# Layer-normalised cross-attention and Fourier-domain feed-forward layer with residuals

A Trainium2 kernel in raw Bass, and a series of changes to it. Each change is traced through the code, then its result is given.

The kernel splits the weights, keys, values and the feed-forward matrix into high and low parts, and pushes 64 tiles of 128 rows through a software pipeline. Every queue runs the pipeline through `steps`, apart from an early loop for k = -7 to -3 on the gpsimd, scalar and vector queues: Python steps up to k = 7 with b = 0, a `Fori` over the middle batches, and a Python tail. The sync queue loads and stores `rows` in groups of two tiles through eight slots and issues the transposing DMAs. The tensor queue multiplies into PSUM, the scalar and vector queues evacuate, normalise and split, and the gpsimd queue computes residues, row scales and bias additions. Explicit semaphores order the queues against each other; `due` drops waits for counts of zero or less, and each `x_in` and `y_out` semaphore serves one group position of a batch.

## The inputs

The reference program's inputs, by name, type and shape:

~~~text
x: float32 [8, 1024, 512]
ctx_1024: float32 [8, 64, 512]
L0_xattn_Wq: float32 [512, 512]
L0_xattn_bq: float32 [512]
L0_xattn_Wk: float32 [512, 512]
L0_xattn_bk: float32 [512]
L0_xattn_Wv: float32 [512, 512]
L0_xattn_bv: float32 [512]
L0_xattn_Wo: float32 [512, 512]
L0_xattn_bo: float32 [512]
L0_ffn_w_freq_real: float32 [512, 512]
L0_ffn_w_freq_imag: float32 [512, 512]
L0_ffn_bias: float32 [512]
~~~

## The kernel

This version passes the check below.

~~~python
from contextlib import ExitStack
import numpy as np
import concourse.bass as bass
from concourse import mybir
F32 = mybir.dt.float32
F32R = mybir.dt.float32r
F16 = mybir.dt.float16
I32 = mybir.dt.int32
ALU = mybir.AluOpType
ACT = mybir.ActivationFunctionType
AX = mybir.AxisListType
RMAX = bass.bass_isa.ReduceOp.max
P = 128
EPS = 1e-5
HIGH, LOW = 0, 1
PASSES = ((HIGH, HIGH), (HIGH, LOW), (LOW, HIGH))
EXPONENT_BITS = 0x7F800000
LN_GAIN = 10
TOP = 13
P_GAIN = 14
LOAD, STAT1, NORM1, PAIR = -7, -5, -4, -2
VALUES, PROJECT, FORWARD, RESULT = 1, 2, 3, 4
def tables(D):
    a = 2 * (P * np.arange(D // 2 // P)[None, None, :, None] + np.arange(P)[:, None, None, None]) \
        + np.arange(2)[None, :, None, None]
    angle = 2 * np.pi * ((a * np.arange(D // 2)) % D) / D
    return np.stack([np.cos(angle), np.sin(angle)], axis=1).astype(np.float32)
def xattn_ffn_kernel(nc, x, ctx, Wq, bq, Wk, bk, Wv, bv, Wo, bo, w_real, w_imag, bias, cos_sin, identity, out):
    B, S, D = x.shape
    KEYS = ctx.shape[1]
    HEADS = 16
    HD = D // HEADS
    C = D // P
    HALF = D // 2
    PAIRS = HEADS // 2
    HPC = P // HD
    TPB = S // P
    TILES = B * TPB
    TG = 2
    GROUPS = TPB // TG
    VW = 2 * HD + 2
    SCALE = 1.0 / float(np.sqrt(np.float32(HD)))
    assert TPB == 8 and C == 4 and KEYS * 2 == P and B * KEYS == D and B > 2
    x_groups = x.rearrange("b (g p t) f -> (b g) p t f", p=P, t=TG)
    out_groups = out.rearrange("b (g p t) f -> (b g) p t f", p=P, t=TG)
    stack = ExitStack()
    with stack:
        def sb(name, shape, dt, where=stack):
            return where.enter_context(nc.sbuf_tensor(name, shape, dt))
        def ps(name, shape):
            return stack.enter_context(nc.psum_tensor(name, shape, F32))
        def sem(name):
            return stack.enter_context(nc.semaphore(name))
        key_blocks = sb("key_blocks", [P, 2, B, C, HPC * KEYS], F16)
        value_blocks = sb("value_blocks", [P, 2, B, PAIRS, VW], F16)
        WqT = sb("WqT", [P, 2, C, C, P], F16)
        WoT = sb("WoT", [P, 2, C, C, P], F16)
        ffn = sb("ffn", [P, 2, C, D], F16)
        bo_rows = sb("bo_rows", [P, D], F32)
        bias_rows = sb("bias_rows", [P, D], F32)
        ident = sb("ident", [P, P], F32)
        bias_cols = sb("bias_cols", [P, 3, C], F32)
        peaks = sb("peaks", [P, 3, 8], F32)
        powers = sb("powers", [P, 8], F32)
        gains = sb("gains", [P, 3, 8], F32)
        factors = sb("factors", [P, 4], F32)
        minus_half = sb("minus_half", [P, 1], F32)
        wide = sb("wide", [P, C, D], F32)
        early = ExitStack()
        turned = sb("turned", [P, 2, 2, C, D], F32R, early)
        spectra = turned
        trig = sb("trig", [P, 3, 2, 2, 2, HALF], F32R, early)
        odd = sb("odd", [P, 2, HALF], F32, early)
        sums = sb("sums", [P, 2, D], F32, early)
        columns = sb("columns", [P, 2, 2, 2, 2, 2, P], F32R, early)
        raw = sb("raw", [P, 3, C, D], F32, early)
        keys = sb("keys", [P, C, D], F32, early)
        parts = sb("parts", [P, 2, C, D], F16, early)
        bv_rows = sb("bv_rows", [P, D], F32, early)
        early.close()
        q_sum = sb("q_sum", [P, 2, 2, 2 * P], F32)
        q = sb("q", [P, 2, 2, C, 2 * P], F16)
        shifted = sb("shifted", [P, HEADS, KEYS], F32)
        prob = sb("prob", [P, HEADS * KEYS], F32)
        prob_parts = sb("prob_parts", [P, 2, 2, HEADS * KEYS], F16)
        probT = sb("probT", [P, 2, 2, PAIRS, P], F16)
        o_rows = sb("o_rows", [P, 2, D], F32)
        o_parts = sb("o_parts", [P, 2, 2, D], F16)
        oT = sb("oT", [P, 2, 2, C, P], F16)
        n2 = sb("n2", [P, 2, D], F32)
        n2_parts = sb("n2_parts", [P, 2, 2, D], F16)
        n2T = sb("n2T", [P, 2, 2, C, P], F16)
        most = sb("most", [P, 2, HEADS], F32)
        per_sum = sb("per_sum", [P, 2, HEADS], F32)
        stats = sb("stats", [P, 2, 2, 6], F32)
        moments = sb("moments", [P, 2, 4, 2], F32)
        vareps = sb("vareps", [P, 2, 4], F32)
        rstd = sb("rstd", [P, 2, 4], F32)
        rows = sb("rows", [P, 2 * GROUPS, TG, D], F32)
        n1 = sb("n1", [P, 2, D], F32)
        n1_parts = sb("n1_parts", [P, 2, 2, 2, D], F16)
        n1T = sb("n1T", [P, 2, 2, 2, C, P], F16)
        ps_q = ps("ps_q", [P, 2, 2 * P])
        ps_proj = ps("ps_proj", [P, D])
        ps_ffn = ps("ps_ffn", [P, D])
        ps_spare = ps("ps_spare", [P, D])
        ps_s = ps("ps_s", [P, 2, D])
        ps_o = ps("ps_o", [P, PAIRS, P])
        banks = [ps_q[:].rearrange("p a b -> p (a b)"),
                 ps_proj[:], ps_ffn[:], ps_spare[:], ps_s[:, 0, :], ps_s[:, 1, :],
                 ps_o[:, 0:4, :].rearrange("p a b -> p (a b)"), ps_o[:, 4:8, :].rearrange("p a b -> p (a b)")]
        ctx_in, wk_in, wv_in, trig_in, ident_in = map(sem, ("ctx_in", "wk_in", "wv_in", "trig_in", "ident_in"))
        real_in, imag_in, wq_in, wo_in = map(sem, ("real_in", "imag_in", "wq_in", "wo_in"))
        cols_in, bv_in, rows_in = map(sem, ("cols_in", "bv_in", "rows_in"))
        turn_made, key_made, value_made, g_made, a_made = map(sem, ("turn_made", "key_made", "value_made", "g_made", "a_made"))
        turn_hi, turn_lo, key_kept, value_kept = map(sem, ("turn_hi", "turn_lo", "key_kept", "value_kept"))
        trig_hi, trig_lo, trig_neg, cols_hi, cols_lo = map(sem, ("trig_hi", "trig_lo", "trig_neg", "cols_hi", "cols_lo"))
        g_odd, g_sum, g_hi, g_lo, a_odd, a_sum = map(sem, ("g_odd", "g_sum", "g_hi", "g_lo", "a_odd", "a_sum"))
        peak_own, peak_all, gain_ready, chain = map(sem, ("peak_own", "peak_all", "gain_ready", "chain"))
        bound_ready, query_ready = map(sem, ("bound_ready", "query_ready"))
        part_hi, part_lo, weight_turned, keys_spread, values_spread = map(
            sem, ("part_hi", "part_lo", "weight_turned", "keys_spread", "values_spread"))
        filled, ones_set, ffn_hi, ffn_lo = map(sem, ("filled", "ones_set", "ffn_hi", "ffn_lo"))
        bn1, mv1, ve1, rs1, n1_made, n1_hi, n1_lo = map(sem, ("bn1", "mv1", "ve1", "rs1", "n1_made", "n1_hi", "n1_lo"))
        q_made, q_kept, q_hi, q_lo = map(sem, ("q_made", "q_kept", "q_hi", "q_lo"))
        s_made, s_max, s_shifted, p_made, p_hi, p_lo = map(
            sem, ("s_made", "s_max", "s_shifted", "p_made", "p_hi", "p_lo"))
        o_made, o_rec, o_kept, o_hi, o_lo = map(sem, ("o_made", "o_rec", "o_kept", "o_hi", "o_lo"))
        proj_made, xb_made, x2_made, bn2, mv2, ve2, rs2 = map(
            sem, ("proj_made", "xb_made", "x2_made", "bn2", "mv2", "ve2", "rs2"))
        n2_made, n2_hi, n2_lo, ffn_made, x2b_made, y_made = map(
            sem, ("n2_made", "n2_hi", "n2_lo", "ffn_made", "x2b_made", "y_made"))
        x_in, y_out = ([sem(f"{name}_{group}") for group in range(GROUPS)] for name in ("x_in", "y_out"))
        n1_turned, p_turned, o_turned, n2_turned = (
            [sem(f"{name}_{turn}") for turn in range(2)] for name in ("n1_turned", "p_turned", "o_turned", "n2_turned"))
        def due(eng, *waits, alone=False):
            waits = [(semaphore, value) for semaphore, value in waits if not isinstance(value, int) or value > 0]
            if alone and any(not isinstance(value, int) for _, value in waits):
                waits = [(semaphore, value if isinstance(value, int) else eng.to_reg(value)) for semaphore, value in waits]
                eng.wait_ge(waits[0][0], 1)
            for semaphore, value in waits:
                eng.wait_ge(semaphore, value)
        def steps(eng, step, first=LOAD):
            for k in range(first, TPB):
                step(0, k)
            with eng.Fori(1, B - 1) as b:
                for k in range(TPB):
                    step(b, k)
            for k in range(TPB * (B - 1), TILES + RESULT):
                step(0, k)
        def on(b, k):
            return not isinstance(b, int) or 0 <= k < TILES
        def at(b, k):
            return b * TPB + k
        def slot_of(b, group):
            return ((b + group // GROUPS) % 2) * GROUPS + group % GROUPS
        def row_tile(b, k):
            return rows[:, slot_of(b, k // TG), k % TG, :]
        PQ, PB, PK, PV, PO, PA, PBIAS = range(7)
        SCORES, PROJ, FFN, QUERY = range(4)
        block = stack.enter_context(nc.Block())
        def rounds(b, t, each=TPB):
            return b * (each // 2) + t // 2
        @block.sync
        def _(sp):
            weight_rows = "(r p) f -> p r f"
            spectrum_rows = "(c p a) o -> a p c o"
            sp.dma_start(raw[:, 0], ctx.rearrange("b k f -> (b k) f").rearrange(weight_rows, p=P)).then_inc(ctx_in, 16)
            sp.dma_start(ident[:], identity).then_inc(ident_in, 16)
            sp.dma_start(raw[:, 1], Wk.rearrange(weight_rows, p=P)).then_inc(wk_in, 16)
            with nc.allow_non_contiguous_dma(reason="two biases as columns, 4 KB"):
                sp.dma_start(bias_cols[:, 0, :], bq.rearrange("(c p) -> p c", p=P)).then_inc(cols_in, 16)
                sp.dma_start(bias_cols[:, 1, :], bk.rearrange("(c p) -> p c", p=P)).then_inc(cols_in, 16)
            sp.dma_start(wide[:].rearrange("p r n -> p (r n)"), cos_sin).then_inc(trig_in, 16)
            sp.dma_start(raw[:, 2], Wv.rearrange(weight_rows, p=P)).then_inc(wv_in, 16)
            sp.dma_start(bv_rows[:], bv.partition_broadcast(P)).then_inc(bv_in, 16)
            sp.dma_start(bo_rows[:], bo.partition_broadcast(P)).then_inc(rows_in, 16)
            sp.dma_start(bias_rows[:], bias.partition_broadcast(P)).then_inc(rows_in, 16)
            sp.wait_ge(turn_made, C)
            for a in range(2):
                sp.dma_start(raw[:, 0, 2 * a:2 * a + 2, :], w_real.rearrange(spectrum_rows, p=P, a=2)[a]).then_inc(real_in, 16)
            sp.wait_ge(turn_made, 2 * C)
            for a in range(2):
                sp.dma_start(raw[:, 1, 2 * a:2 * a + 2, :], w_imag.rearrange(spectrum_rows, p=P, a=2)[a]).then_inc(imag_in, 16)
            sp.wait_ge(turn_made, 3 * C)
            sp.dma_start(raw[:, 2], Wq.rearrange(weight_rows, p=P)).then_inc(wq_in, 16)
            for n, turned_weight in enumerate((WqT, WoT)):
                sp.wait_ge(part_lo, 3 + n)
                if n == 0:
                    sp.dma_start(raw[:, 2], Wo.rearrange(weight_rows, p=P)).then_inc(wo_in, 16)
                sp.dma_start_transpose(turned_weight[:].rearrange("p a r c o -> p (a r c) o"),
                                       parts[:].rearrange("p a r f -> p (a r f)")).then_inc(weight_turned, 16)
            sp.wait_ge(g_made, 2 * C)
            sp.wait_ge(weight_turned, 32)
            sp.wait_ge(g_hi, 2 * C)
            sp.wait_ge(g_lo, 2 * C)
            def step(b, k):
                if on(b, k - FORWARD):
                    t = k - FORWARD
                    due(sp, (n2_lo, at(b, t) + 1),
                            (ffn_made, at(b, t) - 1), alone=True)
                    sp.dma_start_transpose(n2T[:, t % 2].rearrange("p a c n -> p (a c) n"),
                                           n2_parts[:, t % 2].rearrange("p a f -> p (a f)")).then_inc(n2_turned[t % 2], 16)
                if (k - RESULT) % TG == TG - 1 and on(b, k - RESULT):
                    t = k - RESULT
                    due(sp, (y_made, at(b, t) + 1), alone=True)
                    group = t // TG
                    sp.dma_start(out_groups[b * GROUPS + group],
                                 rows[:, slot_of(b, group)]).then_inc(y_out[group % GROUPS], 16)
                if (k - LOAD) % TG == 0 and on(b, k - LOAD):
                    group = (k - LOAD) // TG
                    due(sp, (y_out[group % GROUPS], (b + group // GROUPS - 1) * 16), alone=True)
                    sp.dma_start(rows[:, slot_of(b, group)],
                                 x_groups[b * GROUPS + group]).then_inc(x_in[group % GROUPS], 16)
                if (k - NORM1) % 2 == 1 and on(b, k - NORM1):
                    t = k - NORM1
                    ring = (t // 2) % 2
                    due(sp, (n1_lo, at(b, t) + 1),
                            (q_made, at(b, t) - 3), alone=True)
                    sp.dma_start_transpose(n1T[:, ring].rearrange("p a t c n -> p (a t c) n"),
                                           n1_parts[:, ring].rearrange("p a t f -> p (a t f)")).then_inc(n1_turned[ring], 16)
                if on(b, k - VALUES):
                    t = k - VALUES
                    due(sp, (o_lo, at(b, t) + 1),
                            (proj_made, at(b, t) - 1), alone=True)
                    sp.dma_start_transpose(oT[:, t % 2].rearrange("p a c n -> p (a c) n"),
                                           o_parts[:, t % 2].rearrange("p a f -> p (a f)")).then_inc(o_turned[t % 2], 16)
                if on(b, k):
                    due(sp, (p_lo, at(b, k) + 1),
                            (o_made, at(b, k) - 1), alone=True)
                    sp.dma_start_transpose(probT[:, k % 2].rearrange("p a g n -> p (a g) n"),
                                           prob_parts[:, k % 2].rearrange("p a f -> p (a f)")).then_inc(p_turned[k % 2], 16)
            steps(sp, step)
            for done in y_out:
                sp.wait_ge(done, B * 16)
        @block.gpsimd
        def _(pool):
            pool.memset(minus_half[:], -0.5).then_inc(filled, 1)
            pool.memset(value_blocks[:].rearrange("p a b g w -> p (a b g w)").bitcast(F32), 0.0).then_inc(filled, 1)
            pool.memset(key_blocks[:].rearrange("p a b c w -> p (a b c w)").bitcast(F32), 0.0).then_inc(filled, 1)
            pool.wait_ge(filled, 3)
            for head in range(2):
                rows_of = slice(head * KEYS, head * KEYS + KEYS)
                pool.memset(value_blocks[rows_of, HIGH, :, :, 2 * HD + head:2 * HD + head + 1], 1.0).then_inc(ones_set, 1)
            pool.wait_ge(ones_set, 2)
            peaks_seen = [0]
            def peak_of_all(col):
                peaks_seen[0] += 1
                pool.wait_ge(peak_own, peaks_seen[0])
                pool.partition_all_reduce(peaks[:, 1, col:col + 1], peaks[:, 0, col:col + 1], P, RMAX).then_inc(peak_all, 1)
            def rest(to, whole, high):
                return pool.tensor_tensor(to, whole, high, ALU.subtract)
            peak_of_all(PBIAS)
            peak_of_all(PK)
            for n in range(4):
                for which in range(2):
                    pool.wait_ge(cols_hi, 2 * n + which + 1)
                    rest(columns[:, n % 2, which, LOW].rearrange("p a c o -> p (a c) o"),
                         raw[:, which].rearrange("p r (o a) -> p r o a", a=2)[:, :, P * (n % 2):P * (n % 2) + P, n // 2],
                         columns[:, n % 2, which, HIGH].rearrange("p a c o -> p (a c) o").bitcast(F32)).then_inc(cols_lo, 1)
                if n < 3:
                    peak_of_all((PV, PQ, PO)[n])
            def deviation(b, t, moments_made, sum_made, done, norm):
                slot = slice(t % 4, t % 4 + 1)
                due(pool, (moments_made, at(b, t) + 1), alone=True)
                pool.tensor_scalar(vareps[:, norm, slot], moments[:, norm, t % 4, 1:2], EPS, 2.0 ** (-2 * LN_GAIN),
                                   ALU.add, ALU.mult).then_inc(sum_made, 1)
                due(pool, (sum_made, at(b, t) + 1), alone=True)
                pool.tensor_tensor(rstd[:, norm, slot], vareps[:, norm, slot], minus_half[:], ALU.pow).then_inc(done, 1)
            def step(b, k):
                if on(b, k - FORWARD):
                    t = k - FORWARD
                    due(pool, (n2_hi, at(b, t) + 1), alone=True)
                    rest(n2_parts[:, t % 2, LOW], n2[:, t % 2], n2_parts[:, t % 2, HIGH]).then_inc(n2_lo, 1)
                if on(b, k - STAT1):
                    deviation(b, k - STAT1, mv1, ve1, rs1, 0)
                if on(b, k - FORWARD):
                    t = k - FORWARD
                    due(pool, (n2_made, at(b, t) + 1), alone=True)
                    row = row_tile(b, t)
                    pool.tensor_tensor(row, row, bias_rows[:], ALU.add).then_inc(x2b_made, 1)
                if on(b, k - NORM1):
                    t = k - NORM1
                    due(pool, (n1_hi, at(b, t) + 1), alone=True)
                    rest(n1_parts[:, (t // 2) % 2, LOW, t % 2], n1[:, t % 2],
                         n1_parts[:, (t // 2) % 2, HIGH, t % 2]).then_inc(n1_lo, 1)
                    if k == NORM1:
                        pool.wait_ge(rows_in, 32)
                    row = row_tile(b, t)
                    pool.tensor_tensor(row, row, bo_rows[:], ALU.add).then_inc(xb_made, 1)
                if on(b, k - PAIR):
                    t = k - PAIR
                    due(pool, (q_hi, at(b, t) + 1), alone=True)
                    half = slice(2 * (t % 2), 2 * (t % 2) + 2)
                    rest(q[:, (t // 2) % 2, LOW, half], q_sum[:, t % 2], q[:, (t // 2) % 2, HIGH, half]).then_inc(q_lo, 1)
                if on(b, k - PROJECT):
                    deviation(b, k - PROJECT, mv2, ve2, rs2, 1)
            for k in range(LOAD, -2):
                step(0, k)
            peak_of_all(PA)
            steps(pool, step, first=-2)
        @block.scalar
        def _(act):
            def high(to, whole, col=None):
                if col is None:
                    return act.activation(to, whole, ACT.Copy)
                return act.activation(to, whole, ACT.Identity, bias=0.0, scale=gains[:, 1, col:col + 1])
            def turn(n):
                act.wait_ge(turn_made, n + 1)
                high(turned[:, min(n // C, 1), HIGH, n % C], banks[n % 8 if n < 8 else 4 + n % C]).then_inc(turn_hi, 1)
            for n in range(2 * C):
                turn(n)
            act.wait_ge(trig_in, 16)
            tables_in = wide[:].rearrange("p (t r) n -> p t (r n)", t=2)
            trig_flat = trig[:].rearrange("p t s a c n -> p t s (a c n)")
            high(trig_flat[:, 0:2, HIGH], tables_in).then_inc(trig_hi, 1)
            act.wait_ge(cols_in, 32)
            for j in range(C):
                act.wait_ge(key_made, j + 1)
                act.activation(keys[:, j], banks[j], ACT.Identity, bias=bias_cols[:, 1, j:j + 1]).then_inc(key_kept, 1)
            for n in range(2 * C, 3 * C):
                turn(n)
            act.wait_ge(trig_hi, 1)
            act.mul(trig_flat[:, 2, HIGH], trig_flat[:, 0, HIGH].bitcast(F32), -1.0)
            act.wait_ge(trig_lo, 1)
            act.mul(trig_flat[:, 2, LOW], trig_flat[:, 0, LOW].bitcast(F32), -1.0).then_inc(trig_neg, 1)
            def column_parts(n):
                if n == 0:
                    act.wait_ge(real_in, 32)
                    act.wait_ge(imag_in, 32)
                if n >= 2:
                    act.wait_ge(g_made, 2 * n - 2)
                for which in range(2):
                    high(columns[:, n % 2, which, HIGH].rearrange("p a c o -> p (a c) o"),
                         raw[:, which].rearrange("p r (o a) -> p r o a", a=2)[:, :, P * (n % 2):P * (n % 2) + P, n // 2]
                         ).then_inc(cols_hi, 1)
            def spectrum(n):
                bank = banks[(4 + n) % 8]
                act.wait_ge(g_made, n + 1)
                if n >= 2:
                    act.wait_ge(g_sum, 2 * n - 2)
                act.activation(odd[:, n % 2], bank[:, HALF:], ACT.Copy).then_inc(g_odd, 1)
                act.wait_ge(g_sum, 2 * n + 2)
                if n == 0:
                    act.wait_ge(value_made, C)
                high(spectra[:, n % 2, HIGH, n // 2], sums[:, n % 2]).then_inc(g_hi, 1)
            def split(n, whole, col):
                act.wait_ge(gain_ready, n + 1)
                high(parts[:, HIGH], whole, col).then_inc(part_hi, 1)
            column_parts(0)
            column_parts(1)
            split(0, keys[:], PK)
            spectrum(0)
            spectrum(1)
            column_parts(2)
            act.wait_ge(keys_spread, 8)
            split(1, wide[:], PV)
            spectrum(2)
            spectrum(3)
            column_parts(3)
            act.wait_ge(values_spread, 8)
            split(2, raw[:, 2], PQ)
            spectrum(4)
            spectrum(5)
            act.wait_ge(weight_turned, 16)
            split(3, raw[:, 2], PO)
            spectrum(6)
            spectrum(7)
            def matrix(n):
                act.wait_ge(a_made, n + 1)
                if n >= 2:
                    act.wait_ge(a_sum, 2 * n - 2)
                act.activation(odd[:, n % 2], banks[4 + n][:, HALF:], ACT.Copy).then_inc(a_odd, 1)
            def step(b, k):
                if on(b, k - FORWARD):
                    t = k - FORWARD
                    due(act, (n2_made, at(b, t) + 1))
                    due(act, (n2_turned[t % 2], rounds(b, t) * 16))
                    high(n2_parts[:, t % 2, HIGH], n2[:, t % 2]).then_inc(n2_hi, 1)
                if on(b, k - NORM1):
                    t = k - NORM1
                    due(act, (n1_made, at(b, t) + 1))
                    due(act, (n1_turned[t // 2 % 2], rounds(b, t // 2, TPB // 2) * 16))
                    high(n1_parts[:, (t // 2) % 2, HIGH, t % 2], n1[:, t % 2]).then_inc(n1_hi, 1)
                if on(b, k):
                    if k == 0 and isinstance(b, int):
                        act.wait_ge(query_ready, 2)
                    due(act, (s_shifted, at(b, k) + 1))
                    due(act, (p_lo, at(b, k)))
                    act.activation(prob[:], shifted[:].rearrange("p h n -> p (h n)"), ACT.Exp,
                                   scale=factors[:, SCORES:SCORES + 1]).then_inc(p_made, 1)
                    act.wait_ge(p_made, at(b, k) + 1)
                    due(act, (p_turned[k % 2], rounds(b, k) * 16))
                    act.activation(prob_parts[:, k % 2, HIGH], prob[:], ACT.Copy, scale=2.0 ** P_GAIN).then_inc(p_hi, 1)
                if on(b, k - PAIR):
                    t = k - PAIR
                    if k == PAIR:
                        act.wait_ge(query_ready, 2)
                    due(act, (q_made, at(b, t) + 1))
                    due(act, (q_lo, at(b, t) - 1))
                    for i in range(2):
                        j = 2 * (t % 2) + i
                        last = act.activation(q_sum[:, t % 2, i], ps_q[:, i], ACT.Identity,
                                              bias=bias_cols[:, 2, j:j + 1], scale=factors[:, QUERY:QUERY + 1])
                    last.then_inc(q_kept, 1)
                    act.wait_ge(q_kept, at(b, t) + 1)
                    due(act, (s_made, at(b, t // 2 * 2) - 2))
                    high(q[:, (t // 2) % 2, HIGH, 2 * (t % 2):2 * (t % 2) + 2], q_sum[:, t % 2]).then_inc(q_hi, 1)
                if on(b, k - VALUES):
                    t = k - VALUES
                    due(act, (o_kept, at(b, t) + 1))
                    due(act, (o_turned[t % 2], rounds(b, t) * 16))
                    high(o_parts[:, t % 2, HIGH], o_rows[:, t % 2]).then_inc(o_hi, 1)
            for n in range(C):
                matrix(n)
            for k in range(LOAD, -2):
                step(0, k)
            act.wait_ge(gain_ready, 5)
            high(ffn[:, HIGH], wide[:], PA).then_inc(ffn_hi, 1)
            steps(act, step, first=-2)
        @block.vector
        def _(dve):
            links = [0]
            def link(instruction):
                links[0] += 1
                instruction.then_inc(chain, 1)
                dve.wait_ge(chain, links[0])
            def rest(to, whole, high):
                return dve.tensor_tensor(to, whole, high, ALU.subtract)
            def turn(n):
                dve.wait_ge(turn_hi, n + 1)
                rest(turned[:, min(n // C, 1), LOW, n % C], banks[n % 8 if n < 8 else 4 + n % C],
                     turned[:, min(n // C, 1), HIGH, n % C].bitcast(F32)).then_inc(turn_lo, 1)
            def own_peak(col, whole):
                dve.tensor_reduce(peaks[:, 0, col:col + 1], whole, AX.X, ALU.max,
                                  apply_absolute_value=True).then_inc(peak_own, 1)
            def power(col, number, clipped=False):
                if not clipped:
                    dve.wait_ge(peak_all, number)
                    link(dve.tensor_scalar(peaks[:, 2, col:col + 1], peaks[:, 1, col:col + 1], 1e-30, None, ALU.max))
                link(dve.tensor_scalar(powers[:, col:col + 1].bitcast(I32), peaks[:, 2, col:col + 1].bitcast(I32),
                                       EXPONENT_BITS, None, ALU.bitwise_and))
                link(dve.reciprocal(gains[:, 0, col:col + 1], powers[:, col:col + 1]))
            def gain(col):
                dve.tensor_scalar(gains[:, 1, col:col + 1], gains[:, 0, col:col + 1], 2.0 ** TOP, None,
                                  ALU.mult).then_inc(gain_ready, 1)
            def split_rest(n, to, whole, high, col, hi_done, lo_done):
                dve.wait_ge(hi_done, n + 1)
                dve.scalar_tensor_tensor(out=to, in0=whole, scalar=gains[:, 1, col:col + 1], in1=high,
                                         op0=ALU.mult, op1=ALU.subtract).then_inc(lo_done, 1)
            for n in range(2 * C):
                turn(n)
            dve.wait_ge(trig_hi, 1)
            tables_in = wide[:].rearrange("p (t r) n -> p t (r n)", t=2)
            trig_flat = trig[:].rearrange("p t s a c n -> p t s (a c n)")
            rest(trig_flat[:, 0:2, LOW], tables_in, trig_flat[:, 0:2, HIGH].bitcast(F32)).then_inc(trig_lo, 1)
            dve.wait_ge(cols_in, 32)
            own_peak(PBIAS, bias_cols[:, 0, :])
            dve.wait_ge(key_kept, C)
            own_peak(PK, keys[:].rearrange("p c n -> p (c n)"))
            for n in range(2 * C, 3 * C):
                turn(n)
            power(PK, 2)
            gain(PK)
            dve.wait_ge(bv_in, 16)
            dve.wait_ge(trig_lo, 1)
            for r in range(C):
                dve.wait_ge(value_made, r + 1)
                dve.tensor_tensor(wide[:, r], banks[r], bv_rows[:], ALU.add).then_inc(value_kept, 1)
            def spread_keys():
                dve.wait_ge(filled, 3)
                dve.wait_ge(part_lo, 1)
                for part in range(2):
                    for h in range(HPC):
                        of = slice(HD * h, HD * h + HD)
                        dve.tensor_copy(key_blocks[of, part, :, :, KEYS * h:KEYS * h + KEYS],
                                        parts[of, part].rearrange("p c (b n) -> p b c n", b=B)).then_inc(keys_spread, 1)
            def spread_values():
                dve.wait_ge(ones_set, 2)
                dve.wait_ge(part_lo, 2)
                for part in range(2):
                    for b in range(2):
                        for h in range(2):
                            dve.tensor_copy(
                                value_blocks[KEYS * h:KEYS * h + KEYS, part, b::2, :, HD * h:HD * h + HD],
                                parts[KEYS * b:KEYS * b + KEYS, part].rearrange("p r (g h d) -> p r g h d", h=2, d=HD)[:, :, :, h]
                            ).then_inc(values_spread, 1)
            def spectrum(n):
                bank = banks[(4 + n) % 8]
                dve.wait_ge(g_odd, n + 1)
                if n >= 2:
                    dve.wait_ge(g_hi, n - 1)
                for half, op in enumerate((ALU.add, ALU.subtract)):
                    dve.tensor_tensor(sums[:, n % 2, HALF * half:HALF * half + HALF], bank[:, :HALF], odd[:, n % 2],
                                      op).then_inc(g_sum, 1)
                dve.wait_ge(g_hi, n + 1)
                rest(spectra[:, n % 2, LOW, n // 2], sums[:, n % 2],
                     spectra[:, n % 2, HIGH, n // 2].bitcast(F32)).then_inc(g_lo, 1)
            spectrum(0)
            dve.wait_ge(value_kept, C)
            own_peak(PV, wide[:].rearrange("p c n -> p (c n)"))
            split_rest(0, parts[:, LOW], keys[:], parts[:, HIGH], PK, part_hi, part_lo)
            spectrum(1)
            spread_keys()
            power(PV, 3)
            gain(PV)
            spectrum(2)
            split_rest(1, parts[:, LOW], wide[:], parts[:, HIGH], PV, part_hi, part_lo)
            dve.wait_ge(wq_in, 16)
            own_peak(PQ, raw[:, 2].rearrange("p c n -> p (c n)"))
            spectrum(3)
            power(PBIAS, 1)
            power(PQ, 4)
            spread_values()
            gain(PQ)
            link(dve.scalar_tensor_tensor(out=peaks[:, 2, PB:PB + 1], in0=peaks[:, 2, PQ:PQ + 1], scalar=float(D),
                                          in1=peaks[:, 2, PBIAS:PBIAS + 1], op0=ALU.mult, op1=ALU.add))
            power(PB, 0, clipped=True)
            link(dve.tensor_scalar(gains[:, 1, PB:PB + 1], gains[:, 0, PB:PB + 1], 2.0 ** (TOP + 1), None, ALU.mult))
            dve.tensor_scalar(bias_cols[:, 2, :], bias_cols[:, 0, :], gains[:, 1, PB:PB + 1], None, ALU.mult)
            dve.tensor_scalar(factors[:, QUERY:QUERY + 1], powers[:, PQ:PQ + 1], gains[:, 1, PB:PB + 1],
                              2.0 ** -(TOP + LN_GAIN), ALU.mult, ALU.mult).then_inc(query_ready, 1)
            dve.tensor_scalar(factors[:, SCORES:SCORES + 1], powers[:, PB:PB + 1], powers[:, PK:PK + 1],
                              SCALE * 2.0 ** -(2 * TOP + 1), ALU.mult, ALU.mult).then_inc(query_ready, 1)
            spectrum(4)
            split_rest(2, parts[:, LOW], raw[:, 2], parts[:, HIGH], PQ, part_hi, part_lo)
            dve.wait_ge(wo_in, 16)
            own_peak(PO, raw[:, 2].rearrange("p c n -> p (c n)"))
            spectrum(5)
            power(PO, 5)
            gain(PO)
            link(dve.tensor_scalar(factors[:, PROJ:PROJ + 1], powers[:, PV:PV + 1], powers[:, PO:PO + 1],
                                   2.0 ** -(2 * TOP), ALU.mult, ALU.mult))
            spectrum(6)
            split_rest(3, parts[:, LOW], raw[:, 2], parts[:, HIGH], PO, part_hi, part_lo)
            spectrum(7)
            def stat(row, t, first_done, done, norm, count):
                dve.bn_stats(stats[:, norm, t % 2], row).then_inc(first_done, 1)
                due(dve, (first_done, count), alone=True)
                dve.bn_aggr(moments[:, norm, t % 4], stats[:, norm, t % 2]).then_inc(done, 1)
            def normal(to, row, t, norm):
                return dve.tensor_scalar(to, row, moments[:, norm, t % 4, 0:1], rstd[:, norm, t % 4:t % 4 + 1],
                                         ALU.subtract, ALU.mult)
            def step(b, k):
                if on(b, k - RESULT):
                    t = k - RESULT
                    row = row_tile(b, t)
                    due(dve, (ffn_made, at(b, t) + 1))
                    due(dve, (x2b_made, at(b, t) + 1))
                    dve.scalar_tensor_tensor(out=row, in0=ps_ffn[:], scalar=factors[:, FFN:FFN + 1], in1=row,
                                             op0=ALU.mult, op1=ALU.add).then_inc(y_made, 1)
                if on(b, k - FORWARD):
                    t = k - FORWARD
                    due(dve, (rs2, at(b, t) + 1))
                    due(dve, (n2_lo, at(b, t) - 1))
                    normal(n2[:, t % 2], row_tile(b, t), t, 1).then_inc(n2_made, 1)
                if on(b, k - NORM1):
                    t = k - NORM1
                    due(dve, (rs1, at(b, t) + 1))
                    due(dve, (n1_lo, at(b, t) - 1))
                    normal(n1[:, t % 2], row_tile(b, t), t, 0).then_inc(n1_made, 1)
                if on(b, k):
                    due(dve, (s_made, at(b, k) + 1))
                    scores = ps_s[:].rearrange("p a (h n) -> p (a h) n", n=KEYS)
                    dve.tensor_reduce(most[:, k % 2], scores, AX.X, ALU.max).then_inc(s_max, 1)
                    dve.wait_ge(s_max, at(b, k) + 1)
                    due(dve, (p_made, at(b, k)))
                    dve.tensor_tensor(shifted[:], scores, most[:, k % 2].unsqueeze(2).to_broadcast([P, HEADS, KEYS]),
                                      ALU.subtract).then_inc(s_shifted, 1)
                if on(b, k - STAT1):
                    t = k - STAT1
                    if t % TG == 0:
                        due(dve, (x_in[t // TG % GROUPS], (b + t // TG // GROUPS + 1) * 16), alone=True)
                    stat(row_tile(b, t), t, bn1, mv1, 0, at(b, t) + 1)
                if on(b, k - VALUES):
                    t = k - VALUES
                    due(dve, (o_made, at(b, t) + 1))
                    dve.reciprocal(per_sum[:, t % 2].rearrange("p (g h) -> p g h", h=2),
                                   ps_o[:, :, 2 * HD:VW]).then_inc(o_rec, 1)
                    dve.wait_ge(o_rec, at(b, t) + 1)
                    due(dve, (o_lo, at(b, t) - 1))
                    dve.tensor_tensor(
                        o_rows[:, t % 2].rearrange("p (g h d) -> p g h d", h=2, d=HD),
                        ps_o[:, :, 0:2 * HD].rearrange("p g (h d) -> p g h d", h=2),
                        per_sum[:, t % 2].rearrange("p (g h) -> p g h", h=2).unsqueeze(3).to_broadcast([P, PAIRS, 2, HD]),
                        ALU.mult).then_inc(o_kept, 1)
                if on(b, k):
                    due(dve, (p_hi, at(b, k) + 1))
                    dve.scalar_tensor_tensor(out=prob_parts[:, k % 2, LOW], in0=prob[:], scalar=2.0 ** P_GAIN,
                                             in1=prob_parts[:, k % 2, HIGH], op0=ALU.mult,
                                             op1=ALU.subtract).then_inc(p_lo, 1)
                if on(b, k - VALUES):
                    t = k - VALUES
                    due(dve, (o_hi, at(b, t) + 1))
                    rest(o_parts[:, t % 2, LOW], o_rows[:, t % 2], o_parts[:, t % 2, HIGH]).then_inc(o_lo, 1)
                if on(b, k - PROJECT):
                    t = k - PROJECT
                    row = row_tile(b, t)
                    due(dve, (proj_made, at(b, t) + 1))
                    due(dve, (xb_made, at(b, t) + 1))
                    dve.scalar_tensor_tensor(out=row, in0=ps_proj[:], scalar=factors[:, PROJ:PROJ + 1], in1=row,
                                             op0=ALU.mult, op1=ALU.add).then_inc(x2_made, 1)
                    due(dve, (x2_made, at(b, t) + 1), alone=True)
                    stat(row, t, bn2, mv2, 1, at(b, t) + 1)
            for n in range(C):
                dve.wait_ge(a_odd, n + 1)
                for half, op in enumerate((ALU.add, ALU.subtract)):
                    if n == 0 and half == 0:
                        dve.wait_ge(part_lo, 2)
                    dve.tensor_tensor(wide[:, n, HALF * half:HALF * half + HALF], banks[4 + n][:, :HALF], odd[:, n % 2],
                                      op).then_inc(a_sum, 1)
            for k in range(LOAD, -2):
                step(0, k)
            dve.wait_ge(a_sum, 2 * C)
            own_peak(PA, wide[:].rearrange("p c n -> p (c n)"))
            power(PA, 6)
            gain(PA)
            split_rest(0, ffn[:, LOW], wide[:], ffn[:, HIGH], PA, ffn_hi, ffn_lo)
            link(dve.tensor_scalar(factors[:, FFN:FFN + 1], powers[:, PA:PA + 1], 2.0 ** -(TOP + LN_GAIN) / D, None, ALU.mult))
            steps(dve, step, first=-2)
        @block.tensor
        def _(pe):
            def turn(n, slot):
                for r in range(C):
                    last = pe.transpose(banks[n % 8 if n < 8 else 4 + n % C][:, P * r:P * r + P],
                                        raw[:, slot, r, P * (n % C):P * (n % C) + P], ident[:])
                last.then_inc(turn_made, 1)
            pe.wait_ge(ident_in, 16)
            for slot, arrived in enumerate((ctx_in, wk_in)):
                pe.wait_ge(arrived, 16)
                for n in range(C * slot, C * slot + C):
                    turn(n, slot)
            pe.wait_ge(turn_lo, 2 * C)
            for j in range(C):
                for c in range(C):
                    for i, (left, right) in enumerate(PASSES):
                        last = pe.matmul(banks[j], turned[:, 1, left, c, P * j:P * j + P], turned[:, 0, right, c],
                                         start=(c == 0 and i == 0), stop=(c == C - 1 and i == 2))
                last.then_inc(key_made, 1)
            pe.wait_ge(wv_in, 16)
            for n in range(2 * C, 3 * C):
                turn(n, 2)
            pe.wait_ge(turn_lo, 3 * C)
            for r in range(C):
                pe.wait_ge(key_kept, r + 1)
                for c in range(C):
                    for i, (left, right) in enumerate(PASSES):
                        last = pe.matmul(banks[r], turned[:, 0, left, c, P * r:P * r + P], turned[:, 1, right, c],
                                         start=(c == 0 and i == 0), stop=(c == C - 1 and i == 2))
                last.then_inc(value_made, 1)
            pe.wait_ge(trig_neg, 1)
            for n in range(2 * C):
                quarter, imaginary = n // 2, n % 2
                if not imaginary:
                    pe.wait_ge(cols_lo, 2 * quarter + 2)
                if 4 <= n:
                    pe.wait_ge(value_kept, C)
                bank = banks[(4 + n) % 8]
                for parity in range(2):
                    products = [(which, table, c, left, right)
                                for which, table in enumerate((1, 2) if imaginary else (0, 1))
                                for c in range(2) for left, right in PASSES]
                    for i, (which, table, c, left, right) in enumerate(products):
                        last = pe.matmul(bank[:, HALF * parity:HALF * parity + HALF],
                                         columns[:, quarter % 2, which, left, parity, c],
                                         trig[:, table, right, parity, c],
                                         start=(i == 0), stop=(i == len(products) - 1))
                last.then_inc(g_made, 1)
            pe.wait_ge(g_lo, 2 * C)
            for n in range(C):
                for parity in range(2):
                    products = [(which, c, left, right) for c in range(2) for which in range(2) for left, right in PASSES]
                    for i, (which, c, left, right) in enumerate(products):
                        last = pe.matmul(banks[4 + n][:, HALF * parity:HALF * parity + HALF],
                                         spectra[:, which, left, 2 * parity + c, P * n:P * n + P],
                                         trig[:, which, right, parity, c],
                                         start=(i == 0), stop=(i == len(products) - 1))
                last.then_inc(a_made, 1)
            pe.wait_ge(a_sum, 2 * C)
            def step(b, k):
                if on(b, k):
                    if k == 0 and isinstance(b, int):
                        pe.wait_ge(keys_spread, 8)
                    due(pe, (q_lo, at(b, k // 2 * 2) + 2))
                    due(pe, (s_shifted, at(b, k)))
                    for j in range(C):
                        for i, (left, right) in enumerate(PASSES):
                            last = pe.matmul(ps_s[:, j // 2, 2 * P * (j % 2):2 * P * (j % 2) + 2 * P],
                                             q[:, (k // 2) % 2, left, j, P * (k % 2):P * (k % 2) + P],
                                             key_blocks[:, right, b + k // TPB if not isinstance(b, int) else k // TPB, j],
                                             start=(i == 0), stop=(i == 2))
                    last.then_inc(s_made, 1)
                if on(b, k - PAIR):
                    t = k - PAIR
                    if k == PAIR:
                        pe.wait_ge(weight_turned, 16)
                    due(pe, (n1_turned[t // 2 % 2], rounds(b, t // 2, TPB // 2) * 16 + 16))
                    due(pe, (q_kept, at(b, t)))
                    for i in range(2):
                        j = 2 * (t % 2) + i
                        for c in range(C):
                            for n, (left, right) in enumerate(PASSES):
                                last = pe.matmul(ps_q[:, i], WqT[:, left, j, c], n1T[:, (t // 2) % 2, right, :, c, :],
                                                 start=(c == 0 and n == 0), stop=(c == C - 1 and n == 2))
                    last.then_inc(q_made, 1)
                if on(b, k - VALUES):
                    t = k - VALUES
                    if t == 0 and isinstance(b, int):
                        pe.wait_ge(values_spread, 8)
                    due(pe, (p_turned[t % 2], rounds(b, t) * 16 + 16))
                    due(pe, (o_kept, at(b, t)))
                    batch = b + t // TPB if not isinstance(b, int) else t // TPB
                    for g in range(PAIRS):
                        for i, (left, right) in enumerate(PASSES):
                            width = VW if right == HIGH else 2 * HD
                            last = pe.matmul(ps_o[:, g, :width], probT[:, t % 2, left, g],
                                             value_blocks[:, right, batch, g, :width],
                                             start=(i == 0), stop=(i == 2))
                    last.then_inc(o_made, 1)
                if on(b, k - PROJECT):
                    t = k - PROJECT
                    if t == 0 and isinstance(b, int):
                        pe.wait_ge(weight_turned, 32)
                    due(pe, (o_turned[t % 2], rounds(b, t) * 16 + 16))
                    due(pe, (x2_made, at(b, t)))
                    for c in range(C):
                        for i, (left, right) in enumerate(PASSES):
                            last = pe.matmul(ps_proj[:], oT[:, t % 2, left, c], WoT[:, right, :, c, :],
                                             start=(c == 0 and i == 0), stop=(c == C - 1 and i == 2))
                    last.then_inc(proj_made, 1)
                if on(b, k - FORWARD):
                    t = k - FORWARD
                    if t == 0 and isinstance(b, int):
                        pe.wait_ge(ffn_lo, 1)
                    due(pe, (n2_turned[t % 2], rounds(b, t) * 16 + 16))
                    due(pe, (y_made, at(b, t)))
                    for c in range(C):
                        for i, (left, right) in enumerate(PASSES):
                            last = pe.matmul(ps_ffn[:], n2T[:, t % 2, left, c], ffn[:, right, c],
                                             start=(c == 0 and i == 0), stop=(c == C - 1 and i == 2))
                    last.then_inc(ffn_made, 1)
            steps(pe, step)
_INS = ["x", "ctx_1024", "L0_xattn_Wq", "L0_xattn_bq", "L0_xattn_Wk", "L0_xattn_bk", "L0_xattn_Wv", "L0_xattn_bv",
        "L0_xattn_Wo", "L0_xattn_bo", "L0_ffn_w_freq_real", "L0_ffn_w_freq_imag", "L0_ffn_bias"]
def kernel(**inputs):
    import numpy as _np
    import concourse.bacc as _bacc
    from concourse import mybir as _mybir
    from concourse.bass_utils import run_bass_kernel_spmd as _run
    nc = _bacc.Bacc("TRN2", target_bir_lowering=False, num_devices=1)
    arrays, args = {}, []
    def given(name, a):
        arrays[name] = a
        args.append(nc.dram_tensor(name, a.shape, _mybir.dt.from_np(a.dtype), kind="ExternalInput").ap())
    for name in _INS:
        given(f"in_{name}_dram", _np.ascontiguousarray(inputs[name]))
    width = inputs["x"].shape[-1]
    given("cos_sin_dram", _np.ascontiguousarray(tables(width).reshape(P, -1)))
    given("identity_dram", _np.eye(P, dtype=_np.float32))
    shape = inputs["x"].shape
    args.append(nc.dram_tensor("out_dram", shape, _mybir.dt.float32, kind="ExternalOutput").ap())
    xattn_ffn_kernel(nc, *args)
    r = _run(nc, [arrays], core_ids=[0])
    return r.results[0]["out_dram"]
~~~

## The check

Each version is built for the chip and then run in the instruction-level simulator with its race detector on. The run must end, and the outputs must be finite and agree with the reference within bounds. A version can fail by a data race (a PSUM bank conflict among them), a semaphore race, a deadlock, NaN or inf, wrong values, a read of memory that it has not written, or a refusal by the build. The simulator fills memory that was never written with NaN and refuses most reads of bytes that still belong to an earlier tile.

## Change 1, to the kernel above

~~~diff
--- before.py
+++ after.py
@@ -570,7 +570,7 @@
                 if on(b, k - STAT1):
                     t = k - STAT1
                     if t % TG == 0:
-                        due(dve, (x_in[t // TG % GROUPS], (b + t // TG // GROUPS + 1) * 16), alone=True)
+                        due(dve, (x_in[t // TG % 2], rounds(b, t // TG, GROUPS) * 16 + 16), alone=True)
                     stat(row_tile(b, t), t, bn1, mv1, 0, at(b, t) + 1)
                 if on(b, k - VALUES):
                     t = k - VALUES
@@ -609,7 +609,7 @@
                         dve.wait_ge(part_lo, 2)
                     dve.tensor_tensor(wide[:, n, HALF * half:HALF * half + HALF], banks[4 + n][:, :HALF], odd[:, n % 2],
                                       op).then_inc(a_sum, 1)
-            for k in range(LOAD, -2):
+            for k in range(STAT1 - 2, -2):
                 step(0, k)
             dve.wait_ge(a_sum, 2 * C)
             own_peak(PA, wide[:].rearrange("p c n -> p (c n)"))
~~~

The vector queue's wait for loaded rows now indexes `x_in` modulo 2 with a count from `rounds`, and its early loop starts at `STAT1 - 2` instead of `LOAD`. Two things are to be checked: whether each `x_in` semaphore and count waited on matches the load that fills that group's `rows` slot, and whether the vector queue's early loop covers the same steps as before.

`GROUPS` is 4 and `TG` is 2. The sync queue loads group g at step 2g - 7 and adds 16 to `x_in[group % GROUPS]`, so each of four semaphores takes one load per batch. The vector queue waits for tile 4, the start of group 2, at step -1. There `t // TG % 2` is 0 and `rounds(b, t // TG, GROUPS) * 16 + 16` is 32. Group 2's load raises `x_in_2`; the second addition to `x_in_0` is group 4's, at sync step 1.

The early loop `range(STAT1 - 2, -2)` runs from -7 to -3, the same steps that `LOAD` = -7 gives, so that place holds.

In step -1 the sync queue loads group 3, leaving `x_in_0` at 16, then waits for `n1_lo` to reach 4. The gpsimd queue makes that fourth increment in its step -1, behind `deviation(b, k - STAT1, mv1, ve1, rs1, 0)` for tile 4, which waits for `mv1` to reach 5. The fifth `mv1` comes from `stat` on tile 4, behind the vector queue's wait for `x_in_0`. The three queues hold each other for ever.

Verdict: it deadlocks.

Result: the version deadlocked.

~~~text
DeadlockException: Deadlock detected!
simulate(): machine quiescent with 43 timeline(s) still parked — deadlock:
  core 0 I-1370: parked on SemWait { wait: SyncWait { sync_type: semaphore, id: 151, ant_name: Some("n1_made"), wait_mode: sem_ge_imm, wait_value: Some(5), wait_reg: None }, receive_overhead_ns: 4 }
  core 0 I-2160: parked on SemWait { wait: SyncWait { sync_type: semaphore, id: 182, ant_name: Some("x_in_0"), wait_mode: sem_ge_imm, wait_value: Some(32), wait_reg: None }, receive_overhead_ns: 7 }
  core 0 I-2162: parked on DeviceAcquire { device: Engine { engine: DVE, component: WAIT_STAGE }, role: OTHER, parts: DeviceParts { mask: 65535, mode: 0 } }
  core 0 I-2164: parked on DeviceAcquire { device: Engine { engine: DVE, component: WAIT_STAGE }, role: OTHER, parts: DeviceParts { mask: 65535, mode: 0 } }
[cut]
~~~

## Change 2, to the kernel above

~~~diff
--- before.py
+++ after.py
@@ -18,7 +18,7 @@
 LN_GAIN = 10
 TOP = 13
 P_GAIN = 14
-LOAD, STAT1, NORM1, PAIR = -7, -5, -4, -2
+STAT1, NORM1, PAIR = -5, -4, -2
 VALUES, PROJECT, FORWARD, RESULT = 1, 2, 3, 4
 def tables(D):
     a = 2 * (P * np.arange(D // 2 // P)[None, None, :, None] + np.arange(P)[:, None, None, None]) \
@@ -36,8 +36,7 @@
     HPC = P // HD
     TPB = S // P
     TILES = B * TPB
-    TG = 2
-    GROUPS = TPB // TG
+    TG = 4
     VW = 2 * HD + 2
     SCALE = 1.0 / float(np.sqrt(np.float32(HD)))
     assert TPB == 8 and C == 4 and KEYS * 2 == P and B * KEYS == D and B > 2
@@ -96,7 +95,7 @@
         moments = sb("moments", [P, 2, 4, 2], F32)
         vareps = sb("vareps", [P, 2, 4], F32)
         rstd = sb("rstd", [P, 2, 4], F32)
-        rows = sb("rows", [P, 2 * GROUPS, TG, D], F32)
+        rows = sb("rows", [P, 4, TG, D], F32)
         n1 = sb("n1", [P, 2, D], F32)
         n1_parts = sb("n1_parts", [P, 2, 2, 2, D], F16)
         n1T = sb("n1T", [P, 2, 2, 2, C, P], F16)
@@ -130,9 +129,9 @@
             sem, ("proj_made", "xb_made", "x2_made", "bn2", "mv2", "ve2", "rs2"))
         n2_made, n2_hi, n2_lo, ffn_made, x2b_made, y_made = map(
             sem, ("n2_made", "n2_hi", "n2_lo", "ffn_made", "x2b_made", "y_made"))
-        x_in, y_out = ([sem(f"{name}_{group}") for group in range(GROUPS)] for name in ("x_in", "y_out"))
-        n1_turned, p_turned, o_turned, n2_turned = (
-            [sem(f"{name}_{turn}") for turn in range(2)] for name in ("n1_turned", "p_turned", "o_turned", "n2_turned"))
+        x_in, y_out, n1_turned, p_turned, o_turned, n2_turned = (
+            [sem(f"{name}_{turn}") for turn in range(2)]
+            for name in ("x_in", "y_out", "n1_turned", "p_turned", "o_turned", "n2_turned"))
         def due(eng, *waits, alone=False):
             waits = [(semaphore, value) for semaphore, value in waits if not isinstance(value, int) or value > 0]
             if alone and any(not isinstance(value, int) for _, value in waits):
@@ -140,7 +139,7 @@
                 eng.wait_ge(waits[0][0], 1)
             for semaphore, value in waits:
                 eng.wait_ge(semaphore, value)
-        def steps(eng, step, first=LOAD):
+        def steps(eng, step, first=STAT1 - 2):
             for k in range(first, TPB):
                 step(0, k)
             with eng.Fori(1, B - 1) as b:
@@ -152,10 +151,9 @@
             return not isinstance(b, int) or 0 <= k < TILES
         def at(b, k):
             return b * TPB + k
-        def slot_of(b, group):
-            return ((b + group // GROUPS) % 2) * GROUPS + group % GROUPS
         def row_tile(b, k):
-            return rows[:, slot_of(b, k // TG), k % TG, :]
+            group = k // TG
+            return rows[:, ((b + group // 2) % 2) * 2 + group % 2, k % TG, :]
         PQ, PB, PK, PV, PO, PA, PBIAS = range(7)
         SCORES, PROJ, FFN, QUERY = range(4)
         block = stack.enter_context(nc.Block())
@@ -205,13 +203,13 @@
                     t = k - RESULT
                     due(sp, (y_made, at(b, t) + 1), alone=True)
                     group = t // TG
-                    sp.dma_start(out_groups[b * GROUPS + group],
-                                 rows[:, slot_of(b, group)]).then_inc(y_out[group % GROUPS], 16)
-                if (k - LOAD) % TG == 0 and on(b, k - LOAD):
-                    group = (k - LOAD) // TG
-                    due(sp, (y_out[group % GROUPS], (b + group // GROUPS - 1) * 16), alone=True)
-                    sp.dma_start(rows[:, slot_of(b, group)],
-                                 x_groups[b * GROUPS + group]).then_inc(x_in[group % GROUPS], 16)
+                    sp.dma_start(out_groups[b * (TPB // TG) + group],
+                                 rows[:, ((b + group // 2) % 2) * 2 + group % 2]).then_inc(y_out[group % 2], 16)
+                if (k - STAT1 + 2) % TG == 0 and on(b, k - STAT1 + 2):
+                    group = (k - STAT1 + 2) // TG
+                    due(sp, (y_out[group % 2], rounds(b, group - 4, TPB // TG) * 16 + 16), alone=True)
+                    sp.dma_start(rows[:, ((b + group // 2) % 2) * 2 + group % 2],
+                                 x_groups[b * (TPB // TG) + group]).then_inc(x_in[group % 2], 16)
                 if (k - NORM1) % 2 == 1 and on(b, k - NORM1):
                     t = k - NORM1
                     ring = (t // 2) % 2
@@ -232,7 +230,7 @@
                                            prob_parts[:, k % 2].rearrange("p a f -> p (a f)")).then_inc(p_turned[k % 2], 16)
             steps(sp, step)
             for done in y_out:
-                sp.wait_ge(done, B * 16)
+                sp.wait_ge(done, TILES // TG // 2 * 16)
         @block.gpsimd
         def _(pool):
             pool.memset(minus_half[:], -0.5).then_inc(filled, 1)
@@ -295,7 +293,7 @@
                     rest(q[:, (t // 2) % 2, LOW, half], q_sum[:, t % 2], q[:, (t // 2) % 2, HIGH, half]).then_inc(q_lo, 1)
                 if on(b, k - PROJECT):
                     deviation(b, k - PROJECT, mv2, ve2, rs2, 1)
-            for k in range(LOAD, -2):
+            for k in range(STAT1 - 2, -2):
                 step(0, k)
             peak_of_all(PA)
             steps(pool, step, first=-2)
@@ -413,7 +411,7 @@
                     high(o_parts[:, t % 2, HIGH], o_rows[:, t % 2]).then_inc(o_hi, 1)
             for n in range(C):
                 matrix(n)
-            for k in range(LOAD, -2):
+            for k in range(STAT1 - 2, -2):
                 step(0, k)
             act.wait_ge(gain_ready, 5)
             high(ffn[:, HIGH], wide[:], PA).then_inc(ffn_hi, 1)
@@ -570,7 +568,7 @@
                 if on(b, k - STAT1):
                     t = k - STAT1
                     if t % TG == 0:
-                        due(dve, (x_in[t // TG % GROUPS], (b + t // TG // GROUPS + 1) * 16), alone=True)
+                        due(dve, (x_in[t // TG % 2], rounds(b, t // TG, TPB // TG) * 16 + 16), alone=True)
                     stat(row_tile(b, t), t, bn1, mv1, 0, at(b, t) + 1)
                 if on(b, k - VALUES):
                     t = k - VALUES
@@ -609,7 +607,7 @@
                         dve.wait_ge(part_lo, 2)
                     dve.tensor_tensor(wide[:, n, HALF * half:HALF * half + HALF], banks[4 + n][:, :HALF], odd[:, n % 2],
                                       op).then_inc(a_sum, 1)
-            for k in range(LOAD, -2):
+            for k in range(STAT1 - 2, -2):
                 step(0, k)
             dve.wait_ge(a_sum, 2 * C)
             own_peak(PA, wide[:].rearrange("p c n -> p (c n)"))
~~~

The change moves rows in groups of four tiles through four `rows` slots, with two semaphores each for `x_in` and `y_out`, and writes `LOAD` as `STAT1 - 2`. Two things are to be checked: whether each load's `y_out` count covers the store that last used its `rows` slot, and whether each `x_in` wait covers the load of the group that `row_tile` then addresses.

A batch now has two groups, so a group's overall number is G = 2b + group. Its slot, `((b + group // 2) % 2) * 2 + group % 2`, is G mod 4 for Python and `Fori` values of b alike. Group G is loaded at step 4G - 7 and stored at step 4G + 7. The load waits on `y_out[group % 2]` for `rounds(b, group - 4, TPB // TG) * 16 + 16`, the count that store G - 4, the slot's last user, completes. That store was issued two steps earlier and store G - 2 comes six steps later, so only one store can meet the count.

Each load adds 16 to `x_in[group % 2]`. At step 4G - 5 the vector queue waits for 16 * (G // 2 + 1), which load G completes, and `row_tile` addresses slot G mod 4 for its four tiles. Load G + 2 is issued at sync step 4G + 1, after step 4G waited for `p_lo` to reach 4G + 1. The vector queue makes that increment behind its `x_in` wait, so load G + 2 cannot fill the count. The closing waits ask 128 of each `y_out`, eight stores each.

Verdict: it passes the check.

Result: the version passed the check.

## Change 3, on top of change 2

~~~diff
--- before.py
+++ after.py
@@ -36,7 +36,8 @@
     HPC = P // HD
     TPB = S // P
     TILES = B * TPB
-    TG = 4
+    TG = 2
+    GROUPS = TPB // TG
     VW = 2 * HD + 2
     SCALE = 1.0 / float(np.sqrt(np.float32(HD)))
     assert TPB == 8 and C == 4 and KEYS * 2 == P and B * KEYS == D and B > 2
~~~

The change sets `TG` to 2 and defines `GROUPS`, leaving the four `rows` slots and the paired `x_in` and `y_out` semaphores as they are. Two things are to be checked: whether `row_tile` and the DMAs give a group the same slot inside and outside `Fori`, and whether the sync queue issues each `y_out` store before a load that waits for it.

With `TG` at 2 a batch holds four groups. Group 4 reached with b = 0 gets slot 0 from `((b + group // 2) % 2) * 2 + group % 2`; the same group inside `Fori`, at b = 1, gets slot 2. The slots disagree, a fault that needs b = 1 to show.

The load of group 4, at sync step 1, waits for 16 on `y_out_0`, but the same queue issues group 0's store at step 5. The sync queue would block itself there.

A still earlier step breaks. Groups 0, 1 and 2 are loaded at sync steps -7, -5 and -3. Their `y_out` counts are zero or less and `due` drops them, and the first `n1_lo` wait stands behind the third load. Groups 0 and 2 both add 16 to `x_in_0`, and nothing holds load 2 until the vector queue's wait for 16, at step -5, has passed. The Trainium skill's DMA page says that two DMAs in flight on one semaphore can fill a count with part of each. The wait therefore does not prove that group 0 has landed in `rows`.

Verdict: it fails with a semaphore race.

Result: the version failed with a semaphore race.

~~~text
SemaphoreRace: DVE (I-2138) waits for semaphore $182 x_in_0 >= 16, which can be met by SP (I-79) (incremented it to 16) and also by SP (I-81) (incremented it to 32): on hardware the wait may pass after either.
~~~
